# A change to a kernel

A Trainium2 kernel in Tile for eight cores. Each change is traced through the code before it is run; then its result is given, and at the end why.

## The inputs

From the reference program:

~~~python
kernel_name = 'mk_flamingo_gated_d1_seqx_r2_4315b5'
~~~

The reference program's inputs, by name, type and shape, before any split over the cores:

~~~text
x: bfloat16 [2, 2048, 512]
ctx_1024: bfloat16 [2, 154, 512]
g_xattn: bfloat16 [1]
g_ffn: bfloat16 [1]
L0_xattn_W_kv: bfloat16 [512, 1024]
L0_xattn_b_kv: bfloat16 [1024]
L0_xattn_W_o: bfloat16 [512, 512]
L0_xattn_b_o: bfloat16 [512]
L0_ffn_router_w: bfloat16 [512, 8]
L0_ffn_router_b: bfloat16 [8]
L0_ffn_w1: bfloat16 [8, 512, 2048]
L0_ffn_b1: bfloat16 [8, 2048]
L0_ffn_w2: bfloat16 [8, 2048, 512]
L0_ffn_b2: bfloat16 [8, 512]
~~~

## The kernel

This version passes the check below. Lines that stand in the diff are not repeated here, as marked.

~~~python
# ... lines 1 to 3 stand in the diff
from concourse.ap import dram_disjoint_views
BF = mybir.dt.bfloat16
F16 = mybir.dt.float16
F32 = mybir.dt.float32
I32 = mybir.dt.int32
A = mybir.AluOpType
AF = mybir.ActivationFunctionType
AX = mybir.AxisListType
RG = [list(range(8))]
ALL8 = ("core_a", "core_b", "hbm")
NT = 4
H = 16
KV = 154
KP = 160
K = 1024
THR = [0.0, 2.0**-12, 2.0**-9, 2.0**-7, 0.03125, 0.0625, 0.09375, 0.109375, 0.125,
       0.15625, 0.1875, 0.21875, 0.25, 0.3125, 0.375, 0.5]
TOP = 1.0625
def input_shard_spec():
    return {
        "x": ("core_a", ("core_b", "hbm"), None),
        "ctx_1024": ("core_a", None, None),
        "L0_ffn_w1": (ALL8, None, None),
        "L0_ffn_b1": (ALL8, None),
        "L0_ffn_w2": (ALL8, None, None),
        "L0_ffn_b2": (ALL8, None),
# ... lines 30 to 59 stand in the diff
    wkv, bkv = ins["L0_xattn_W_kv"], ins["L0_xattn_b_kv"]
    wo, bo = ins["L0_xattn_W_o"], ins["L0_xattn_b_o"]
# ... lines 62 to 336 stand in the diff
        hi = sb.tile([128, 1], F32, name="hi")
        nc.vector.tensor_tensor(out=hi[:], in0=lo[:], in1=u[:], op=A.add)
        vTf = vT[:].rearrange("p r i -> p (r i)")
        msk = sb.tile([128, 64], BF, name="msk")
# ... lines 341 to 352 stand in the diff
        nc.vector.tensor_tensor(out=pos[:], in0=pos[:], in1=msk[:], op=A.mult)
        slot = sb.tile([128, 32], F32, name="slot")
        nc.vector.tensor_tensor(out=slot[:], in0=pos[:, 0:32], in1=pos[:, 32:64], op=A.add)
        shi = sb.tile([128, 32], F32, name="shi")
        nc.vector.tensor_scalar(out=shi[:], in0=slot[:], scalar1=-16.5, scalar2=1.0 / 32, op0=A.add, op1=A.mult)
        nc.vector.tensor_scalar(out=shi[:], in0=shi[:], scalar1=12582912.0, scalar2=12582912.0,
                                op0=A.add, op1=A.subtract)
        slo = sb.tile([128, 32], F32, name="slo")
        nc.vector.scalar_tensor_tensor(out=slo[:], in0=shi[:], scalar=-32.0, in1=slot[:], op0=A.mult, op1=A.add)
        sl16 = sb.tile([128, 32], F16, name="sl16")
        nc.vector.tensor_scalar(out=sl16[:], in0=slo[:], scalar1=-1.0, scalar2=None, op0=A.add)
        sh16 = sb.tile([128, 32], F16, name="sh16")
# ... lines 365 to 382 stand in the diff
        nc.vector.tensor_reduce(es[:], em[:], axis=AX.X, op=A.add)
        idx = sb.tile([128, 8], I32, name="idx")
        nc.vector.tensor_scalar(out=idx[:], in0=es[:], scalar1=2048.0, scalar2=None, op0=A.add)
        xe = sb.tile([128, 4, K], BF, name="xe", tag="wkvs")
        for g in range(8):
            if g % 4 == 0:
                xg4 = wk.tile([128, 4, 512], BF, name="xg", tag="a0")
# ... lines 390 to 410 stand in the diff
                hp = pp.tile([128, 256], F32, name="mx", bufs=2)
                for c in range(4):
                    nc.tensor.matmul(hp[:], w1s[:, c, 128 * f:128 * f + 128], xe[:, c, 256 * s:256 * s + 256],
                                     start=c == 0, stop=c == 3)
                dst = hT[:, f, 256 * s:256 * s + 256]
                if f % 2 == 0:
                    nc.scalar.activation(dst, hp[:], AF.Relu, bias=b1f[:, f:f + 1])
                else:
                    nc.vector.tensor_scalar(out=dst, in0=hp[:], scalar1=b1f[:, f:f + 1], scalar2=0.0,
                                            op0=A.add, op1=A.max)
        for h in range(2):
            scat = []
            for g in range(8):
                op = pp.tile([128, 256], F32, name="st", bufs=2)
                for f in range(16):
                    nc.tensor.matmul(op[:], hT[:, f, 128 * g:128 * g + 128], w2s[:, f, 256 * h:256 * h + 256],
                                     start=f == 0, stop=f == 15)
                eo = wk.tile([128, 256], BF, name="eo", bufs=8)
                nc.vector.tensor_tensor(out=eo[:], in0=op[:], in1=b2b[:, 256 * h:256 * h + 256], op=A.add)
                si = nc.gpsimd.indirect_dma_start(out=ybuf[h][:, :], out_offset=bass.IndirectOffsetOnAxis(ap=idx[:, g:g + 1], axis=0),
                                             in_=eo[:], in_offset=None)
                tc.declare_no_dep(si.ins, group=f"sc{h}", reason="scatter rows are unique")
                tc.add_to_no_dep_group(f"sc{h}", si.ins)
                scat.append(si.ins.name)
            yin = sb.tile([128, 8, 4, 256], BF, name="yin")
            with tc.collective(replica_groups=RG, shared_outs=[yin[:]], sems=1) as cc:
                n = cc.remote_dma_broadcast_einops(yin[:], ybuf[h][:, :], remote_sem=cc.sems[0],
                                                   rearrange="R (S i p) f -> S p R i f", sizes={"i": 4, "p": 128, "S": 8})
                for nm_ in scat:
                    tc.add_manual_dep(cc.last_trigger.ins, nm_,
                                      mybir.DependencyInfo(mybir.DependencyClass.Sync, mybir.DependencyReason.DATA),
                                      reason="all scatters before the exchange")
# ... lines 443 to 449 stand in the diff
            full = sb.tile([128, 8, NT, 256], BF, name="full", tag="w1s")
            with tc.collective(replica_groups=RG, shared_outs=[full[:]], sems=1) as cc:
                n = cc.remote_dma_broadcast_einops(full[:], fin[:], remote_sem=cc.sems[0],
                                                   repeat="R p i f -> S p R i f")
                cc.wait_inc(cc.sems[0], n, acquire=[full[:]])
            ov = out.rearrange("b s d -> (b s) d").rearrange("(r p) d -> p r d", p=128)
            nc.sync.dma_start(out=ov[:, :, 256 * h:256 * h + 256], in_=full[:].rearrange("p r i f -> p (r i) f"))
~~~

## The check

Each version is built for the chip and then run in the instruction-level simulator with its race detector on. The run must end, and the outputs must be finite and agree with the reference within bounds. A version can fail by a data race, a semaphore race, a deadlock, NaN or inf, wrong values, a read of memory that it has not written, or a refusal by the build. The simulator fills memory that was never written with NaN and refuses most reads of bytes that still belong to an earlier tile. Tile gives a tile its slot at its first write; tiles of one tag take their slots in the order in which the code first writes them, while other ready work may be reordered; a deadlock over slots is found when the kernel is built. The race detector takes semaphore waits and drains, with what follows from them, as order. Queue order serves between TensorE's matmuls and transposes, except in the row-tile case below; on another engine it does not order a compute instruction's write after an earlier compute instruction's read, whatever the distance. It also counts as data races, when nothing orders them, two engines on one PSUM bank and 32-partition quadrant, reads included; two matmuls from different row tiles of one tiling mode into one bank and quadrant; and two Pool instructions in which different Q7 cores both read or both write the same 16 partitions, the cores being counted from each operand's start partition. A wait on an engine's compute instruction covers its earlier compute instructions. Most reads of SBUF or PSUM bytes last written under another tensor's name are refused, padding included.

## Change 1, to the kernel above

~~~diff
--- before.py
+++ after.py
@@ -1,3 +1,4 @@
+import ml_dtypes
 import numpy as np
 import concourse.bass as bass
 from concourse import mybir
@@ -30,30 +31,32 @@
     }
 def _consts():
     p = np.arange(128)
-    parts, off = {}, {}
-    parts["ident"] = np.eye(128)
-    parts["negid"] = -np.eye(128)
-    parts["ltri"] = (p[:, None] < p[None, :]).astype(np.float64) - 1.0
-    parts["ones"] = np.ones((128, 128))
-    parts["hmask"] = (p[:, None] // 32 == np.arange(4)[None, :]) / np.sqrt(32.0)
-    parts["rep32"] = (p[:, None] == (p[None, :] % 32)).astype(np.float64)
-    parts["sel8"] = (p[:, None] == (p[None, :] % 8)).astype(np.float64)
-    parts["e16"] = (p[:, None] // 8 == np.arange(16)[None, :]).astype(np.float64)
-    parts["q4"] = (p[:, None] // 32 == np.arange(4)[None, :]).astype(np.float64)
+    b, h, f = {}, {}, {}
+    b["ident"] = np.eye(128)
+    b["selb"] = (p[:, None] % 32 == 8 * np.arange(4)[None, :])
+    b["selr"] = np.stack([(p[:, None] == 32 * (p[None, :] // 32) + 8 * g) for g in range(4)], axis=1).reshape(128, 512)
+    b["ltri"] = (p[:, None] < p[None, :]).astype(np.float64) - 1.0
+    b["ones"] = np.ones((128, 512))
+    h["rep32"] = (p[:, None] == (p[None, :] % 32))
+    h["e16"] = (p[:, None] // 8 == np.arange(16)[None, :])
+    h["iotav"] = np.tile(np.repeat(np.arange(32.0), 32), (128, 1))
+    h["val"] = np.arange(32)[None, :] * 128.0 + p[:, None] - 2048.0
+    f["ident"] = np.eye(128)
+    f["q4"] = (p[:, None] // 32 == np.arange(4)[None, :])
     thr = np.array(THR)
-    parts["thr0"] = thr[p // 8][:, None]
-    parts["kp"] = (p // 8).astype(np.float64)[:, None]
-    parts["dlo"] = np.tile(np.diff(thr, prepend=0.0), (128, 1))
+    f["thr0"] = thr[p // 8][:, None]
+    f["kp"] = (p // 8)[:, None]
+    f["dlo"] = np.tile(np.diff(thr, prepend=0.0), (128, 1))
     wid = np.append(np.diff(thr), TOP - thr[-1]) / 16.0
-    parts["dw"] = np.tile(np.diff(wid, prepend=0.0), (128, 1))
-    parts["iota32"] = np.tile(np.arange(32.0), (128, 1))
-    parts["val"] = np.arange(32)[None, :] * 128.0 + p[:, None] - 2048.0
-    cols, o = [], 0
-    for k, v in parts.items():
-        off[k] = (o, v.shape[1])
-        o += v.shape[1]
-        cols.append(v)
-    return np.concatenate(cols, axis=1).astype(np.float32), off
+    f["dw"] = np.tile(np.diff(wid, prepend=0.0), (128, 1))
+    packs = []
+    for parts, dt in ((b, ml_dtypes.bfloat16), (h, np.float16), (f, np.float32)):
+        off, o = {}, 0
+        for k, v in parts.items():
+            off[k] = (o, v.shape[1])
+            o += v.shape[1]
+        packs.append((np.concatenate([np.asarray(v, np.float64) for v in parts.values()], axis=1).astype(dt), off))
+    return packs
 def kernel(tc, ins, outs):
     nc = tc.nc
     x, ctx, out = ins["x"], ins["ctx_1024"], outs[0]
@@ -62,275 +65,333 @@
     rw, rb = ins["L0_ffn_router_w"], ins["L0_ffn_router_b"]
     w1, b1 = ins["L0_ffn_w1"], ins["L0_ffn_b1"]
     w2, b2 = ins["L0_ffn_w2"], ins["L0_ffn_b2"]
-    cdata, coff = _consts()
-    cdram = nc.inline_tensor(cdata, name="kconsts")
-    NCOL = cdata.shape[1]
+    (cbd, cbo), (chd, cho), (cfd, cfo) = _consts()
+    cbdr = nc.inline_tensor(cbd, name="kcb")
+    chdr = nc.inline_tensor(chd, name="kch")
+    cfdr = nc.inline_tensor(cfd, name="kcf")
     with tc.sbuf_pool(name="sb", bufs=1) as sb, tc.sbuf_pool(name="wk", bufs=2) as wk, \
             tc.psum_pool(name="pp", bufs=1) as pp, \
             tc.tile_pool(name="dr", bufs=1, space=bass.MemoryType.DRAM) as dp:
+        def ps(shape, tag, dt=F32, bufs=2):
+            return pp.tile(shape, dt, name=tag, bufs=bufs)
+        tpt = pp.tile([128, 2, 512], BF, name="tpt", bufs=1)
+        turn = [0]
+        def half_bank():
+            turn[0] ^= 1
+            return tpt[:, turn[0], :]
+        cx = sb.tile([128, 2, 512], BF, name="cx")
+        nc.sync.dma_start(out=cx[:, 0, :], in_=ctx[0, 0:128, :])
+        nc.scalar.dma_start(out=cx[0:26, 1, :], in_=ctx[0, 128:154, :])
+        idb = sb.tile([128, 128], BF, name="idb")
+        nc.scalar.dma_start(out=idb[:], in_=cbdr[:, 0:128])
         xs = sb.tile([128, NT, 512], BF, name="xs")
-        nc.sync.dma_start(out=xs[:], in_=x.rearrange("b (t p) d -> p (b t) d", p=128))
-        cx = sb.tile([128, 2, 512], BF, name="cx")
-        nc.scalar.dma_start(out=cx[:, 0, :], in_=ctx[0, 0:128, :])
-        nc.scalar.dma_start(out=cx[0:26, 1, :], in_=ctx[0, 128:154, :])
-        cf = sb.tile([128, NCOL], F32, name="cf")
-        nc.scalar.dma_start(out=cf[:], in_=cdram[:, :])
+        xv = x.rearrange("b (t p) d -> p (b t) d", p=128)
+        nc.sync.dma_start(out=xs[:], in_=xv)
+        bkr = sb.tile([1, 1024], BF, name="bkr")
+        nc.scalar.dma_start(out=bkr[:], in_=bkv.rearrange("(o f) -> o f", o=1))
         wkvs = sb.tile([128, 4, 1024], BF, name="wkvs", tag="wkvs")
-        nc.sync.dma_start(out=wkvs[:], in_=wkv.rearrange("(c p) n -> p c n", p=128))
-        bks = sb.tile([128, 4], BF, name="bks")
-        with nc.allow_non_contiguous_dma(reason="small"):
-            for j in range(4):
-                nc.scalar.dma_start(out=bks[32 * j:32 * j + 32, :],
-                                    in_=bkv.rearrange("(g j t d) -> j t d g", j=4, t=2, d=32)[j, 0])
-        bvb = sb.tile([128, 16, 32], BF, name="bvb")
-        nc.scalar.dma_start(out=bvb[:], in_=bkv.rearrange("(o h t d) -> o h t d", o=1, h=16, t=2)[:, :, 1, :].to_broadcast([128, 16, 32]))
-        gx = sb.tile([128, 2], BF, name="gx")
-        nc.scalar.dma_start(out=gx[:, 0:1], in_=ins["g_xattn"].rearrange("(o f) -> o f", o=1).to_broadcast([128, 1]))
-        nc.scalar.dma_start(out=gx[:, 1:2], in_=ins["g_ffn"].rearrange("(o f) -> o f", o=1).to_broadcast([128, 1]))
-        bob = sb.tile([128, 512], BF, name="bob")
-        nc.scalar.dma_start(out=bob[:], in_=bo.rearrange("(o f) -> o f", o=1).to_broadcast([128, 512]))
+        for c in range(2):
+            nc.sync.dma_start(out=wkvs[:, 2 * c:2 * c + 2, :],
+                              in_=wkv[256 * c:256 * c + 256, :].rearrange("(c p) n -> p c n", p=128))
+        NB = cbd.shape[1]
+        cb = sb.tile([128, NB - 128], BF, name="cb")
+        nc.scalar.dma_start(out=cb[:], in_=cbdr[:, 128:NB])
+        gx = sb.tile([1, 2], BF, name="gx")
+        nc.gpsimd.dma_start(out=gx[:, 0:1], in_=ins["g_xattn"].rearrange("(o f) -> o f", o=1))
+        nc.gpsimd.dma_start(out=gx[:, 1:2], in_=ins["g_ffn"].rearrange("(o f) -> o f", o=1))
+        bor = sb.tile([1, 512], BF, name="bor")
+        nc.gpsimd.dma_start(out=bor[:], in_=bo.rearrange("(o f) -> o f", o=1))
+        rbr = sb.tile([1, 8], BF, name="rbr")
+        nc.gpsimd.dma_start(out=rbr[:], in_=rb.rearrange("(o f) -> o f", o=1))
         wos = sb.tile([128, 4, 512], BF, name="wos")
         nc.sync.dma_start(out=wos[:], in_=wo.rearrange("(c p) n -> p c n", p=128))
+        cf = sb.tile([128, cfd.shape[1]], F32, name="cf")
+        nc.sync.dma_start(out=cf[:], in_=cfdr[:, :])
         rws = sb.tile([128, 4, 8], BF, name="rws")
         with nc.allow_non_contiguous_dma(reason="small"):
-            nc.scalar.dma_start(out=rws[:], in_=rw.rearrange("(c p) n -> p c n", p=128))
-        rbb = sb.tile([128, 8], BF, name="rbb")
-        nc.scalar.dma_start(out=rbb[:], in_=rb.rearrange("(o f) -> o f", o=1).to_broadcast([128, 8]))
+            nc.sync.dma_start(out=rws[:], in_=rw.rearrange("(c p) n -> p c n", p=128))
+        b1r = sb.tile([16, 128], BF, name="b1r")
+        nc.sync.dma_start(out=b1r[:], in_=b1[0].rearrange("(c p) -> c p", p=128))
+        b2r = sb.tile([1, 512], BF, name="b2r")
+        nc.sync.dma_start(out=b2r[:], in_=b2[:, :])
+        ch = sb.tile([128, chd.shape[1]], F16, name="ch")
+        nc.sync.dma_start(out=ch[:], in_=chdr[:, :])
         w1s = sb.tile([128, 4, 2048], BF, name="w1s", tag="w1s")
         nc.sync.dma_start(out=w1s[:], in_=w1[0].rearrange("(c p) n -> p c n", p=128))
         w2s = sb.tile([128, 16, 512], BF, name="w2s")
         nc.sync.dma_start(out=w2s[:], in_=w2[0].rearrange("(c p) n -> p c n", p=128))
-        b1s = sb.tile([128, 16], BF, name="b1s")
-        with nc.allow_non_contiguous_dma(reason="small"):
-            nc.scalar.dma_start(out=b1s[:], in_=b1[0].rearrange("(c p) -> p c", p=128))
-        b2b = sb.tile([128, 512], BF, name="b2b")
-        nc.scalar.dma_start(out=b2b[:], in_=b2[:, :].to_broadcast([128, 512]))
+        def cB(k):
+            o, n = cbo[k]
+            return cb[:, o - 128:o - 128 + n]
+        def cH(k, rows=128):
+            o, n = cho[k]
+            return ch[0:rows, o:o + n]
         def c32(k, rows=128):
-            o, n = coff[k]
+            o, n = cfo[k]
             return cf[0:rows, o:o + n]
-        def ccast(k, dt, rows=128):
-            o, n = coff[k]
-            t = sb.tile([rows, n], dt, name=f"c_{k}")
-            nc.gpsimd.tensor_copy(t[:], cf[0:rows, o:o + n])
-            return t
-        idb = ccast("ident", BF)
-        negid = ccast("negid", BF)
-        ltri = ccast("ltri", BF)
-        onesb = ccast("ones", BF)
-        rep32 = ccast("rep32", F16, 32)
-        e16 = ccast("e16", F16)
-        iota32 = ccast("iota32", F16)
-        b1f = sb.tile([128, 16], F32, name="b1f")
-        nc.gpsimd.tensor_copy(b1f[:], b1s[:])
-        bkf = sb.tile([128, 4], F32, name="bkf")
-        nc.gpsimd.tensor_copy(bkf[:], bks[:])
-        tg = sb.tile([128, 2], F32, name="tg")
-        nc.scalar.activation(tg[:], gx[:], AF.Tanh)
+        selb, selr, ltri, ones = cB("selb"), cB("selr").rearrange("p (g m) -> p g m", g=4), cB("ltri"), cB("ones")
+        zt = sb.tile([128, 1024], BF, name="zt")
+        nc.vector.memset(zt[:], 0)
+        warm = sb.tile([1, 1], F32, name="warm")
+        nc.vector.memset(warm[:], 0)
+        nc.scalar.activation(warm[:], warm[:], AF.Exp)
+        one1 = sb.tile([1, 512], BF, name="one1")
+        nc.vector.memset(one1[:], 1.0)
+        onef = sb.tile([1, 128], F32, name="onef")
+        nc.vector.memset(onef[:], 1.0)
         half = sb.tile([128, 1], F32, name="half")
         nc.gpsimd.memset(half[:], -0.5)
-        zt = sb.tile([128, 1024], BF, name="zt")
-        nc.gpsimd.memset(zt[:], 0)
+        mrow = [sb.tile([128, 128], BF, name=f"mrow{i}") for i in range(2)]
+        ktc = sb.tile([128, 4, 4, 32], BF, name="ktc")
+        va0 = sb.tile([128, 16, 33], BF, name="va0")
+        va1 = sb.tile([128, 4, 4, 33], BF, name="va1")
+        nc.gpsimd.memset(ktc[:], 0)
+        for m in mrow:
+            nc.gpsimd.memset(m[:], 0)
+        nc.gpsimd.memset(va0[:, :, 32:33], 1.0)
+        nc.gpsimd.memset(va1[:], 0)
+        for j in range(4):
+            nc.gpsimd.memset(va1[32 * j:32 * j + 26, :, j, 32:33], 1.0)
         ybuf = [dp.tile([4096, 256], BF, name=f"ybuf{h}") for h in range(2)]
         xall = dp.tile([4096, 512], BF, name="xall")
-        xb = sb.tile([128, NT, 512], F32, name="xb", tag="xb")
-        bog = sb.tile([128, 512], F32, name="bog")
-        nc.vector.tensor_scalar(out=bog[:], in0=bob[:], scalar1=tg[:, 0:1], scalar2=None, op0=A.mult)
-        for i in range(NT):
-            nc.gpsimd.tensor_tensor(out=xb[:, i, :], in0=xs[:, i, :], in1=bog[:], op=A.add)
-        def layernorm(dst, src, i):
-            st = wk.tile([128, 6], F32, name="bnst")
+        for h in range(2):
+            for q in range(4):
+                nc.sync.dma_start(out=ybuf[h][1024 * q:1024 * q + 1024, :].rearrange("(a p e) d -> p a (e d)", p=128, a=2),
+                                  in_=zt[:].unsqueeze(1).to_broadcast([128, 2, 1024]))
+        def ln_stats(src, name):
+            st = wk.tile([128, 6], F32, name=name + "st", bufs=4)
             nc.vector.bn_stats(out=st[:], in_=src)
-            mv = wk.tile([128, 2], F32, name="bnmv")
+            mv = wk.tile([128, 2], F32, name=name + "mv", bufs=4)
             nc.vector.bn_aggr(out=mv[:], in_=st[:])
-            ve = wk.tile([128, 1], F32, name="ve")
+            rs = wk.tile([128, 1], F32, name=name + "rs", bufs=4)
+            ve = wk.tile([128, 1], F32, name=name + "ve", bufs=4)
             nc.vector.tensor_scalar(out=ve[:], in0=mv[:, 1:2], scalar1=1e-5, scalar2=None, op0=A.add)
-            rs = wk.tile([128, 1], F32, name="rs")
             nc.gpsimd.tensor_tensor(out=rs[:], in0=ve[:], in1=half[:], op=A.pow)
+            return mv, rs
+        def ln_apply(dst, src, mv, rs):
             nc.vector.tensor_scalar(out=dst, in0=src, scalar1=mv[:, 0:1], scalar2=rs[:, 0:1],
                                     op0=A.subtract, op1=A.mult)
-        def transpose4(dst, src, tag="tp"):
-            t = pp.tile([128, 4, 128], BF, name=tag, bufs=2)
-            for c in range(4):
-                nc.tensor.transpose(t[:, c, :], src[:, 128 * c:128 * c + 128], idb[:])
-            nc.scalar.copy(dst, t[:])
         cxT = sb.tile([128, 4, KP], BF, name="cxT")
-        tcx = pp.tile([128, 4, KP], BF, name="tp", bufs=2)
+        tcx = ps([128, 4, KP], "st", BF)
         for c in range(4):
             nc.tensor.transpose(tcx[:, c, 0:128], cx[:, 0, 128 * c:128 * c + 128], idb[:])
             nc.tensor.transpose(tcx[:, c, 128:154], cx[0:26, 1, 128 * c:128 * c + 128], idb[0:26, 0:26])
         nc.vector.tensor_copy(cxT[:, :, 0:KV], tcx[:, :, 0:KV])
         nc.vector.tensor_copy(cxT[:, :, KV:KP], tcx[:, :, 0:KP - KV])
+        xT = sb.tile([128, NT, 4, 128], BF, name="xT")
+        xn1 = sb.tile([128, NT, 512], BF, name="xn1")
+        lnv = []
+        for i in range(NT):
+            lnv.append(ln_stats(xs[:, i, :], "l1"))
+        for i in range(NT):
+            ln_apply(xn1[:, i, :], xs[:, i, :], *lnv[i])
+            t = ps([128, 4, 128], "av", BF)
+            for c in range(4):
+                nc.tensor.transpose(t[:, c, :], xn1[:, i, 128 * c:128 * c + 128], idb[:])
+            nc.scalar.copy(xT[:, i], t[:])
         wk4 = wkvs[:].rearrange("p c (h t d) -> p c h t d", h=16, t=2)
-        wks = sb.tile([128, 4, 16, 32], BF, name="wks")
-        nc.vector.tensor_copy(wks[:], wk4[:, :, :, 0, :])
-        negr = sb.tile([128, 16, 32], BF, name="negr")
-        nc.gpsimd.tensor_copy(negr[:], negid[:, 0:16].unsqueeze(2).to_broadcast([128, 16, 32]))
-        ktb = sb.tile([128, 4, 4, KP], BF, name="ktb")
-        ktc = sb.tile([128, 4, 4, 32], BF, name="ktc")
-        hm = c32("hmask")
-        for g in range(4):
-            kp = pp.tile([128, 512], F32, name="tp", bufs=2)
-            for c in range(4):
-                nc.tensor.matmul(kp[:, 0:KP], wks[:, c, 4 * g:4 * g + 4, :].rearrange("p h d -> p (h d)"), cxT[:, c, :],
-                                 start=c == 0, stop=c == 3)
-            nc.vector.scalar_tensor_tensor(
-                out=ktb[:, g, :, :], in0=kp[:, 0:KP].unsqueeze(1).to_broadcast([128, 4, KP]),
-                scalar=bkf[:, g:g + 1], in1=hm.unsqueeze(2).to_broadcast([128, 4, KP]),
-                op0=A.add, op1=A.mult)
-            nc.gpsimd.tensor_copy(ktc[:, g, :, :], ktb[:, g, :, 128:160])
-        va0 = sb.tile([128, 16, 33], BF, name="va0")
-        nc.gpsimd.memset(va0[:], 1.0)
-        vp = pp.tile([128, 512], F32, name="tp", bufs=2)
+        bk4 = bkr[:].rearrange("p (h t d) -> p h t d", h=16, t=2)
+        kT = sb.tile([128, 4, KP], BF, name="kT")
+        for g2 in range(2):
+            kp = ps([128, 2, KP], "mx")
+            for gg in range(2):
+                g = 2 * g2 + gg
+                for j in range(4):
+                    h = 4 * g + j
+                    o = kp[32 * j:32 * j + 32, gg, :]
+                    for c in range(4):
+                        nc.tensor.matmul(o, wk4[:, c, h, 0, :], cxT[:, c, :], start=c == 0, stop=False)
+                    nc.tensor.matmul(o, bk4[:, h, 0, :], one1[:, 0:KP], start=False, stop=True)
+            nc.scalar.mul(kT[:, 2 * g2:2 * g2 + 2, :], kp[:], float(1.0 / np.sqrt(32.0)))
+        for j in range(4):
+            r = slice(32 * j, 32 * j + 32)
+            nc.vector.tensor_copy(ktc[r, :, j, :], kT[r, :, 128:160])
+        vp = ps([128, 512], "st")
         for c in range(4):
-            nc.tensor.matmul(vp[:], cxT[:, c, 0:128], wk4[:, c, :, 1, :], start=c == 0, stop=c == 3)
-        nc.vector.tensor_tensor(out=va0[:, :, 0:32], in0=vp[:].rearrange("p (h d) -> p h d", d=32),
-                                in1=bvb[:], op=A.add)
-        va1 = sb.tile([128, 4, 4, 33], BF, name="va1")
-        nc.gpsimd.memset(va1[:], 0)
-        vr = pp.tile([128, 512], F32, name="tp", bufs=2)
+            nc.tensor.matmul(vp[:], cxT[:, c, 0:128], wk4[:, c, :, 1, :], start=c == 0, stop=False)
+        nc.tensor.matmul(vp[:], one1[:, 0:128], bk4[:, :, 1, :], start=False, stop=True)
+        nc.scalar.copy(va0[:, :, 0:32], vp[:].rearrange("p (h d) -> p h d", d=32))
+        vr = ps([128, 512], "st")
         for j in range(4):
             for c in range(4):
                 nc.tensor.matmul(vr[32 * j:32 * j + 32, :], cxT[:, c, 128:160], wk4[:, c, :, 1, :],
-                                 start=c == 0, stop=c == 3)
+                                 start=c == 0, stop=False)
+            nc.tensor.matmul(vr[32 * j:32 * j + 32, :], one1[:, 0:32], bk4[:, :, 1, :], start=False, stop=True)
         vr5 = vr[:].rearrange("p (g j d) -> p g j d", j=4, d=32)
-        bv5 = bvb[:].rearrange("p (g j) d -> p g j d", j=4)
         for j in range(4):
             r = slice(32 * j, 32 * j + 26)
-            nc.vector.tensor_tensor(out=va1[r, :, j, 0:32], in0=vr5[r, :, j, :], in1=bv5[r, :, j, :], op=A.add)
-            nc.vector.memset(va1[r, :, j, 32:33], 1.0)
-        xT = sb.tile([128, NT, 4, 128], BF, name="xT")
-        xn1 = sb.tile([128, NT, 512], BF, name="xn1")
-        for i in range(NT):
-            layernorm(xn1[:, i, :], xs[:, i, :], i)
-            transpose4(xT[:, i], xn1[:, i, :])
+            nc.scalar.copy(va1[r, :, j, 0:32], vr5[r, :, j, :])
+        tgr = sb.tile([1, 2], F32, name="tgr")
+        nc.scalar.activation(tgr[:], gx[:], AF.Tanh)
+        bog = sb.tile([1, 512], BF, name="bog")
+        nc.scalar.mul(bog[:], bor[:], tgr[:, 0:1])
+        tgp = ps([128, 2], "av")
+        nc.tensor.matmul(tgp[:], onef[:], tgr[:], start=True, stop=True)
+        tg = sb.tile([128, 2], F32, name="tg")
+        nc.scalar.copy(tg[:], tgp[:])
         x1 = sb.tile([128, NT, 512], F32, name="x1")
         xn2 = sb.tile([128, NT, 512], BF, name="xn2")
-        sc = sb.tile([128, NT, 8], F32, name="sc")
-        for i in range(NT):
-            mrow = wk.tile([128, 128], BF, name="mrow")
-            nc.gpsimd.memset(mrow[:], 0)
-            h0 = 0
-            while h0 < H:
-                n = min(3, H - h0)
-                mx = pp.tile([128, 512], F32, name="mx", bufs=2)
+        scx = sb.tile([128, NT, 16, 8], F32, name="scx")
+        live = {}
+        GRP = [(0, 3), (3, 3), (6, 3), (9, 3), (12, 2), (14, 2)]
+        def stage_a(i):
+            mr = mrow[i % 2]
+            mo = mr[:].rearrange("p (o r) -> p o r", r=8)
+            for o0, n in GRP:
+                mx = ps([128, 512], "mx")
                 for q in range(n):
-                    h = h0 + q
-                    nc.tensor.matmul(mx[:, q * KV:(q + 1) * KV], xT[:, i, h // 4, :],
-                                     ktb[:, h // 4, h % 4, 0:KV], start=True, stop=True)
-                nc.vector.tensor_reduce(mrow[:, h0:h0 + n],
-                                        mx[:, 0:n * KV].rearrange("p (h k) -> p h k", k=KV),
-                                        axis=AX.X, op=A.max)
-                h0 += n
-            mt = pp.tile([128, 128], BF, name="tp", bufs=2)
-            nc.tensor.transpose(mt[:], mrow[:], idb[:])
+                    j, g = divmod(o0 + q, 4)
+                    r = slice(32 * j, 32 * j + 32)
+                    nc.tensor.matmul(mx[:, q * KV:(q + 1) * KV], xT[r, i, g, :], kT[r, g, 0:KV], start=True, stop=True)
+                nc.vector.tensor_reduce(mo[:, o0:o0 + n, 0], mx[:, 0:n * KV].rearrange("p (h k) -> p h k", k=KV),
+                                        axis=AX.X, op=A.max, negate=True)
+                yield
+            mt = half_bank()[:, 0:128]
+            nc.tensor.transpose(mt, mr[:], idb[:])
             mT = wk.tile([128, 128], BF, name="mT")
-            nc.scalar.copy(mT[:], mt[:])
-            a0 = wk.tile([128, 16, 128], BF, name="a0", tag="a0")
+            nc.scalar.copy(mT[:], mt)
+            live["mT", i] = mT
+            yield
+        def stage_b(i):
+            mT = live["mT", i]
+            a0 = wk.tile([128, 16, 128], BF, name="a0")
             a1 = wk.tile([128, 4, 128], BF, name="a1")
-            s1 = pp.tile([128, 4, 128], F32, name="st", bufs=2)
+            s1 = ps([128, 4, 128], "st")
             for g in range(4):
-                nc.tensor.matmul(s1[:, g, :], ktc[:, g, :, :].rearrange("p j k -> p (j k)"), xT[:, i, g, :], start=True, stop=False)
-                nc.tensor.matmul(s1[:, g, :], negr[:, 4 * g:4 * g + 4, :].rearrange("p j k -> p (j k)"),
-                                 mT[:], start=False, stop=True)
+                nc.tensor.matmul(s1[:, g, :], ktc[:, g, :, :].rearrange("p j k -> p (j k)"), xT[:, i, g, :],
+                                 start=True, stop=False)
+                nc.tensor.matmul(s1[:, g, :], selr[:, g, :], mT[:], start=False, stop=True)
             nc.scalar.activation(a1[:], s1[:], AF.Exp)
+            yield
+            avs = []
             for g in range(4):
-                s0 = pp.tile([128, 4, 128], F32, name="st", bufs=2)
+                s0 = ps([128, 4, 128], "st")
                 for j in range(4):
-                    h = 4 * g + j
-                    nc.tensor.matmul(s0[:, j, :], ktb[:, g, j, 0:128], xT[:, i, g, :], start=True, stop=False)
-                    nc.tensor.matmul(s0[:, j, :], negid[:, h:h + 1].to_broadcast([128, 128]), mT[:],
+                    r = slice(32 * j, 32 * j + 32)
+                    nc.tensor.matmul(s0[:, j, :], kT[r, g, 0:128], xT[r, i, g, :], start=True, stop=False)
+                    nc.tensor.matmul(s0[:, j, :], selb[r, g:g + 1].to_broadcast([32, 128]), mT[r, :],
                                      start=False, stop=True)
                 nc.scalar.activation(a0[:, 4 * g:4 * g + 4, :], s0[:], AF.Exp)
-            av = pp.tile([128, 2, 512], F32, name="av", bufs=1)
-            for g in range(4):
-                b = av[:, g // 2, (g % 2) * 132:(g % 2) * 132 + 132]
-                nc.tensor.matmul(b, a1[:, g, :], va1[:, g, :, :].rearrange("p j d -> p (j d)"),
-                                 start=g % 2 == 0, stop=False, skip_group_check=True)
-            for h in range(H):
-                o = (h % 8) * 33
-                nc.tensor.matmul(av[:, h // 8, o:o + 33], a0[:, h, :], va0[:, h, :],
-                                 start=False, stop=True, skip_group_check=True)
-            av4 = av[:, :, 0:264].rearrange("p b (h d) -> p b h d", d=33)
-            rd = wk.tile([128, 2, 8], F32, name="rd")
-            nc.vector.reciprocal(rd[:], av4[:, :, :, 32])
-            nc.vector.tensor_scalar(out=rd[:], in0=rd[:], scalar1=tg[:, 0:1], scalar2=None, op0=A.mult)
+                yield
+                if g % 2 == 1:
+                    av = ps([128, 264], "av")
+                    for gg in range(2):
+                        nc.tensor.matmul(av[:, gg * 132:gg * 132 + 132], a1[:, g - 1 + gg, :],
+                                         va1[:, g - 1 + gg, :, :].rearrange("p j d -> p (j d)"),
+                                         start=gg == 0, stop=False, skip_group_check=True)
+                    for hh in range(8):
+                        h = 4 * (g - 1) + hh
+                        nc.tensor.matmul(av[:, hh * 33:hh * 33 + 33], a0[:, h, :], va0[:, h, :],
+                                         start=False, stop=True, skip_group_check=True)
+                    avs.append(av)
+            live["av", i] = avs
+            yield
+        def stage_c(i):
             an = wk.tile([128, 512], BF, name="an")
-            nc.vector.tensor_tensor(out=an[:].rearrange("p (b h d) -> p b h d", b=2, d=32),
-                                    in0=av4[:, :, :, 0:32],
-                                    in1=rd[:].unsqueeze(3).to_broadcast([128, 2, 8, 32]), op=A.mult)
+            xp = ps([128, 512], "wo", bufs=1)
+            nc.tensor.matmul(xp[:], idb[:], xs[:, i, :], start=True, stop=False)
+            nc.tensor.matmul(xp[:], one1[:, 0:128], bog[:], start=False, stop=False)
+            for b in range(2):
+                av = live["av", i][b][:].rearrange("p (h d) -> p h d", d=33)
+                rd = wk.tile([128, 8], F32, name="rd")
+                nc.vector.reciprocal(rd[:], av[:, :, 32])
+                nc.vector.scalar_tensor_tensor(
+                    out=an[:, 256 * b:256 * b + 256].rearrange("p (h d) -> p h d", d=32), in0=av[:, :, 0:32],
+                    scalar=tg[:, 0:1], in1=rd[:].unsqueeze(2).to_broadcast([128, 8, 32]), op0=A.mult, op1=A.mult)
+                yield
+            t = half_bank().rearrange("p (c q) -> p c q", c=4)
+            for c in range(4):
+                nc.tensor.transpose(t[:, c, :], an[:, 128 * c:128 * c + 128], idb[:])
             anT = wk.tile([128, 4, 128], BF, name="anT")
-            transpose4(anT[:], an[:])
-            wop = pp.tile([128, 512], F32, name="tp", bufs=2)
-            for c in range(4):
-                nc.tensor.matmul(wop[:], anT[:, c, :], wos[:, c, :], start=c == 0, stop=c == 3)
-            nc.vector.tensor_tensor(out=x1[:, i, :], in0=wop[:], in1=xb[:, i, :], op=A.add)
-            layernorm(xn2[:, i, :], x1[:, i, :], i)
+            nc.scalar.copy(anT[:], t)
+            yield
+            for c in range(4):
+                nc.tensor.matmul(xp[:], anT[:, c, :], wos[:, c, :], start=False, stop=c == 3)
+            nc.scalar.copy(x1[:, i, :], xp[:])
+            yield
+            live["l2", i] = ln_stats(xp[:], "l2")
+            yield
+        def stage_d(i):
+            ln_apply(xn2[:, i, :], x1[:, i, :], *live["l2", i])
+            cc.remote_dma_broadcast_einops(xall[:, :].rearrange("(r i p) f -> r i p f", r=8, i=NT)[:, i], xn2[:, i, :],
+                                           remote_sem=cc.sems[i], repeat="R p f -> S R p f")
+            yield
+            t = half_bank().rearrange("p (c q) -> p c q", c=4)
+            for c in range(4):
+                nc.tensor.transpose(t[:, c, :], xn2[:, i, 128 * c:128 * c + 128], idb[:])
             x2T = wk.tile([128, 4, 128], BF, name="x2T")
-            transpose4(x2T[:], xn2[:, i, :])
-            lg = pp.tile([128, 8], F32, name="tp", bufs=2)
-            for c in range(4):
-                nc.tensor.matmul(lg[:], x2T[:, c, :], rws[:, c, :], start=c == 0, stop=c == 3)
-            lgs = wk.tile([128, 8], F32, name="lgs")
-            nc.vector.tensor_tensor(out=lgs[:], in0=lg[:], in1=rbb[:], op=A.add)
+            nc.scalar.copy(x2T[:], t)
+            yield
+            lg = half_bank().bitcast(F32)[:, 0:8]
+            for c in range(4):
+                nc.tensor.matmul(lg, x2T[:, c, :], rws[:, c, :], start=c == 0, stop=False)
+            nc.tensor.matmul(lg, one1[:, 0:128], rbr[:], start=False, stop=True)
+            yield
             nm = wk.tile([128, 1], F32, name="nm")
-            nc.vector.tensor_reduce(nm[:], lgs[:], axis=AX.X, op=A.max, negate=True)
+            nc.vector.tensor_reduce(nm[:], lg, axis=AX.X, op=A.max, negate=True)
             ex = wk.tile([128, 8], F32, name="ex")
             se = wk.tile([128, 1], F32, name="se")
-            nc.scalar.activation(ex[:], lgs[:], AF.Exp, bias=nm[:, 0:1], accum_out=se[:])
+            nc.scalar.activation(ex[:], lg, AF.Exp, bias=nm[:, 0:1], accum_out=se[:])
+            yield
             nc.vector.reciprocal(se[:], se[:])
-            nc.vector.tensor_scalar(out=sc[:, i, :], in0=ex[:], scalar1=se[:, 0:1], scalar2=None, op0=A.mult)
-        scp = pp.tile([8, 512], F32, name="tp", bufs=2)
+            nc.vector.tensor_scalar(out=scx[:, i], in0=ex[:].unsqueeze(1).to_broadcast([128, 16, 8]),
+                                    scalar1=se[:, 0:1], scalar2=None, op0=A.mult)
+            yield
+        vb = sb.tile([128, 512], F32, name="vb")
+        scT = sb.tile([128, 512], F32, name="scT")
+        with tc.collective(replica_groups=RG, shared_outs=[vb[:], xall[:, :]], sems=5) as cc:
+            for s in range(NT + 3):
+                run = [f(s - k) for k, f in enumerate((stage_a, stage_b, stage_c, stage_d)) if 0 <= s - k < NT]
+                while run:
+                    for gq in list(run):
+                        if next(gq, "end") == "end":
+                            run.remove(gq)
+            scp = ps([128, 512], "st")
+            for i in range(NT):
+                nc.tensor.transpose(scp[:, 128 * i:128 * i + 128], scx[:, i].rearrange("p t e -> p (t e)"), c32("ident"))
+            nc.vector.tensor_copy(scT[:], scp[:])
+            nv = cc.remote_dma_broadcast_einops(vb[:], scT[:], remote_sem=cc.sems[4],
+                                                rearrange="R (t S) f -> S (t R) f", sizes={"t": 16, "S": 8})
+            cc.wait_inc(cc.sems[4], nv, acquire=[vb[:]])
+            for i in range(NT):
+                cc.wait_inc(cc.sems[i], 16, acquire=[xall[:, :].rearrange("(r i p) f -> r i p f", r=8, i=NT)[:, i]])
+        vtp = ps([128, 4, 8], "av")
         for i in range(NT):
-            nc.tensor.transpose(scp[:, 128 * i:128 * i + 128], sc[:, i, :], c32("ident"))
-        scT = sb.tile([8, 512], F32, name="scT")
-        nc.vector.tensor_copy(scT[:], scp[:])
-        vrow = sb.tile([8, 512], F32, name="vrow")
-        with tc.collective(replica_groups=RG, shared_outs=[vrow[:], xall[:, :]], sems=2) as cc:
-            cc.remote_dma_broadcast_einops(vrow[:], scT[:], remote_sem=cc.sems[0], rearrange="R S f -> S R f")
-            n = cc.remote_dma_broadcast_einops(
-                xall[:, :].rearrange("(r i p) f -> r i p f", r=8, i=4), xn2[:],
-                remote_sem=cc.sems[1], repeat="R p i f -> S R i p f")
-            cc.wait_inc(cc.sems[0], 16, acquire=[vrow[:]])
-            cc.wait_inc(cc.sems[1], n, acquire=[xall[:, :]])
-        vb = pp.tile([128, 512], F32, name="st", bufs=2)
-        nc.tensor.matmul(vb[:], c32("sel8", 8), vrow[:], start=True, stop=True)
-        vtp = pp.tile([128, 4, 8], F32, name="tp", bufs=2)
-        for i in range(NT):
-            nc.tensor.transpose(vtp[:, i, :], vrow[:, 128 * i:128 * i + 128], c32("ident", 8)[:, 0:8])
+            nc.tensor.transpose(vtp[:, i, :], vb[0:8, 128 * i:128 * i + 128], c32("ident", 8)[:, 0:8])
         vT = sb.tile([128, 8, 4], F32, name="vT")
         nc.scalar.copy(vT[:], vtp[:].rearrange("p i r -> p r i"))
         junk = sb.tile([128, 512], BF, name="junk")
         thr = c32("thr0")
         lo = u = None
         NPASS = 4
-        for ps in range(NPASS):
-            cnt = sb.tile([128, 1], F16, name=f"cnt{ps}")
+        for it in range(NPASS):
+            cnt = sb.tile([128, 1], F16, name=f"cnt{it}")
             nc.vector.tensor_scalar(out=junk[:], in0=vb[:], scalar1=thr, scalar2=None, op0=A.is_ge,
                                     op1=A.add, accum_out=cnt[:])
-            cp = pp.tile([128, 16], F32, name="tp", bufs=2)
-            nc.tensor.matmul(cp[:], cnt[:].to_broadcast([128, 128]), e16[:], start=True, stop=True)
-            ind = sb.tile([128, 16], F32, name=f"ind{ps}")
-            nlo = sb.tile([128, 1], F32, name=f"lo{ps}")
-            if ps == 0:
-                nu = sb.tile([128, 1], F32, name=f"u{ps}")
+            cp = ps([128, 16], "av")
+            nc.tensor.matmul(cp[:], cnt[:].to_broadcast([128, 128]), cH("e16"), start=True, stop=True)
+            ind = sb.tile([128, 16], F32, name=f"ind{it}")
+            nlo = sb.tile([128, 1], F32, name=f"lo{it}")
+            if it == 0:
+                nu = sb.tile([128, 1], F32, name=f"u{it}")
                 nc.vector.scalar_tensor_tensor(out=ind[:], in0=cp[:], scalar=float(K), in1=c32("dlo"),
                                                op0=A.is_ge, op1=A.mult, accum_out=nlo[:])
                 nc.vector.scalar_tensor_tensor(out=ind[:], in0=cp[:], scalar=float(K), in1=c32("dw"),
                                                op0=A.is_ge, op1=A.mult, accum_out=nu[:])
             else:
-                nm1 = sb.tile([128, 1], F32, name=f"nm{ps}")
+                nm1 = sb.tile([128, 1], F32, name=f"nm{it}")
                 nc.vector.tensor_scalar(out=ind[:], in0=cp[:], scalar1=float(K), scalar2=-1.0, op0=A.is_ge,
                                         op1=A.add, accum_out=nm1[:])
                 nc.vector.scalar_tensor_tensor(out=nlo[:], in0=nm1[:], scalar=u[:, 0:1], in1=lo[:],
                                                op0=A.mult, op1=A.add)
-                nu = sb.tile([128, 1], F32, name=f"u{ps}")
-                if ps < NPASS - 1:
+                nu = sb.tile([128, 1], F32, name=f"u{it}")
+                if it < NPASS - 1:
                     nc.vector.tensor_scalar(out=nu[:], in0=u[:], scalar1=1.0 / 16, scalar2=None, op0=A.mult)
                 else:
                     nu = u
             lo, u = nlo, nu
-            if ps < NPASS - 1:
-                nthr = sb.tile([128, 1], F32, name=f"thr{ps}")
+            if it < NPASS - 1:
+                nthr = sb.tile([128, 1], F32, name=f"thr{it}")
                 nc.vector.scalar_tensor_tensor(out=nthr[:], in0=c32("kp"), scalar=u[:, 0:1], in1=lo[:],
                                                op0=A.mult, op1=A.add)
                 thr = nthr[:, 0:1]
@@ -341,12 +402,12 @@
         nc.vector.tensor_scalar(out=msk[:, 0:32], in0=vTf, scalar1=hi[:, 0:1], scalar2=None, op0=A.is_ge)
         nc.vector.scalar_tensor_tensor(out=msk[:, 32:64], in0=vTf, scalar=lo[:, 0:1], in1=msk[:, 0:32],
                                        op0=A.is_ge, op1=A.subtract)
-        cum = pp.tile([128, 64], F32, name="tp", bufs=2)
-        nc.tensor.matmul(cum[:], ltri[:], msk[:], start=True, stop=True)
-        tot = pp.tile([128, 64], F32, name="tp", bufs=2)
-        nc.tensor.matmul(tot[:], onesb[:], msk[:], start=True, stop=True)
+        cum = ps([128, 64], "av")
+        nc.tensor.matmul(cum[:], ltri, msk[:], start=True, stop=True)
+        tot = ps([128, 64], "av")
+        nc.tensor.matmul(tot[:], ones[:, 0:128], msk[:], start=True, stop=True)
         inc = sb.tile([128, 64], F32, name="inc")
-        nc.vector.tensor_tensor_scan(out=inc[:], data0=onesb[:, 0:64], data1=tot[:], initial=1.0,
+        nc.vector.tensor_tensor_scan(out=inc[:], data0=ones[:, 0:64], data1=tot[:], initial=1.0,
                                      op0=A.mult, op1=A.add)
         pos = sb.tile([128, 64], F32, name="pos")
         nc.vector.tensor_tensor(out=pos[:], in0=cum[:], in1=inc[:], op=A.add)
@@ -365,18 +426,18 @@
         nc.vector.tensor_copy(sh16[:], shi[:])
         ohl = sb.tile([128, 32, 32], F16, name="ohl")
         ohh = sb.tile([128, 32, 32], F16, name="ohh")
-        iob = iota32[:].unsqueeze(1).to_broadcast([128, 32, 32])
-        nc.vector.tensor_tensor(out=ohl[:], in0=iob, in1=sl16[:].unsqueeze(2).to_broadcast([128, 32, 32]), op=A.is_equal)
-        nc.vector.tensor_tensor(out=ohh[:], in0=iob, in1=sh16[:].unsqueeze(2).to_broadcast([128, 32, 32]), op=A.is_equal)
         ohv = sb.tile([128, 32, 32], F16, name="ohv")
-        nc.vector.tensor_tensor(out=ohv[:], in0=ohh[:], in1=c32("val").unsqueeze(2).to_broadcast([128, 32, 32]), op=A.mult)
-        zp = pp.tile([32, 32], F32, name="tp", bufs=2)
+        iov = cH("iotav").rearrange("p (v c) -> p v c", c=32)
+        nc.vector.tensor_tensor(out=ohh[:], in0=iov, in1=sh16[:].unsqueeze(1).to_broadcast([128, 32, 32]), op=A.is_equal)
+        nc.vector.tensor_tensor(out=ohv[:], in0=ohh[:], in1=cH("val").unsqueeze(1).to_broadcast([128, 32, 32]), op=A.mult)
+        nc.vector.tensor_tensor(out=ohl[:], in0=iov, in1=sl16[:].unsqueeze(1).to_broadcast([128, 32, 32]), op=A.is_equal)
+        zp = ps([32, 32], "av")
         for c in range(32):
-            nc.tensor.matmul(zp[:], ohl[:, c, :], ohv[:, c, :], start=c == 0, stop=c == 31)
+            nc.tensor.matmul(zp[:], ohl[:, :, c], ohv[:, :, c], start=c == 0, stop=c == 31)
         zs = sb.tile([32, 32], F16, name="zs")
         nc.vector.tensor_copy(zs[:], zp[:])
-        ep = pp.tile([128, 8, 4], F32, name="tp", bufs=2)
-        nc.tensor.matmul(ep[:].rearrange("p g q -> p (g q)"), rep32[:], zs[:], start=True, stop=True)
+        ep = ps([128, 8, 4], "av")
+        nc.tensor.matmul(ep[:].rearrange("p g q -> p (g q)"), cH("rep32", 32), zs[:], start=True, stop=True)
         em = sb.tile([128, 8, 4], F32, name="em")
         nc.vector.tensor_tensor(out=em[:], in0=ep[:], in1=c32("q4").unsqueeze(1).to_broadcast([128, 8, 4]), op=A.mult)
         es = sb.tile([128, 8], F32, name="es")
@@ -390,21 +451,25 @@
             xg = xg4[:, g % 4, :]
             nc.gpsimd.indirect_dma_start(out=xg, out_offset=None, in_=xall[:, :],
                                          in_offset=bass.IndirectOffsetOnAxis(ap=idx[:, g:g + 1], axis=0))
-            t = pp.tile([128, 4, 128], BF, name="tp", bufs=2)
+            t = ps([128, 4, 128], "av", BF)
             for c in range(4):
                 nc.tensor.transpose(t[:, c, :], xg[:, 128 * c:128 * c + 128], idb[:])
             nc.vector.tensor_copy(xe[:, :, 128 * g:128 * g + 128], t[:])
-        for h in range(2):
-            for q in range(8):
-                nc.sync.dma_start(out=ybuf[h][512 * q:512 * q + 512, :].rearrange("(p a) d -> p (a d)", p=128),
-                                  in_=zt[:])
         scg = sb.tile([128, NT, 8], F32, name="scg")
-        nc.gpsimd.tensor_scalar(out=scg[:], in0=sc[:], scalar1=tg[:, 1:2], scalar2=None, op0=A.mult)
-        dg = sb.tile([128, NT, 8, 128], BF, name="dg", tag="xb")
+        nc.gpsimd.tensor_scalar(out=scg[:], in0=scx[:, :, 0, :], scalar1=tg[:, 1:2], scalar2=None, op0=A.mult)
+        dg = sb.tile([128, NT, 8, 128], BF, name="dg")
         for i in range(NT):
             for e in range(8):
                 nc.gpsimd.tensor_scalar(out=dg[:, i, e, :], in0=idb[:], scalar1=scg[:, i, e:e + 1],
                                         scalar2=None, op0=A.mult)
+        bp = ps([128, 16], "av", BF)
+        nc.tensor.transpose(bp[:], b1r[:], idb[0:16, 0:16])
+        b1f = sb.tile([128, 16], F32, name="b1f")
+        nc.scalar.copy(b1f[:], bp[:])
+        b2p = ps([128, 512], "av")
+        nc.tensor.matmul(b2p[:], one1[:, 0:128], b2r[:], start=True, stop=True)
+        b2b = sb.tile([128, 512], BF, name="b2b")
+        nc.scalar.copy(b2b[:], b2p[:])
         hT = sb.tile([128, 16, K], BF, name="hT")
         for s in range(4):
             for f in range(16):
@@ -443,7 +508,7 @@
                 cc.wait_inc(cc.sems[0], n, acquire=[yin[:]])
             fin = sb.tile([128, NT, 256], BF, name=f"fin{h}")
             for i in range(NT):
-                cpz = pp.tile([128, 256], F32, name="av", bufs=1)
+                cpz = ps([128, 256], "av")
                 for e in range(8):
                     nc.tensor.matmul(cpz[:], dg[:, i, e, :], yin[:, e, i, :], start=e == 0, stop=e == 7)
                 nc.vector.tensor_tensor(out=fin[:, i, :], in0=cpz[:], in1=x1[:, i, 256 * h:256 * h + 256], op=A.add)
~~~

### Trace

1. Hunks in diff order.
- Import of `ml_dtypes`; `_consts` now gives three packs (bf16, fp16, fp32) with new selectors `selb`, `selr`, `iotav`.
- Prologue: new loads `idb`, `cb`, `ch`, `bkr`, `bor`, `rbr`, `b1r`, `b2r`; memsets of `mrow`, `ktc`, `va0`, `va1`; zero fill of `ybuf` moved up.
- PSUM tags become `tpt` (1), `st` (2), `av` (2), `mx` (2), `wo` (1).
- K projection: `ktb`, masked to 128 rows, is replaced by `kT`, which keeps four heads stacked in 32-row bands.
- The attention loop becomes the generators `stage_a` to `stage_d`, interleaved; the exchange of `xn2` goes per tile over `cc.sems[0..3]`, the scores over `cc.sems[4]`.
- Threshold search: `vb` moves to SBUF; slot one-hots are laid out transposed.
- `b1f` and `b2b` are made by PE; `dg` loses its tag; `cpz` uses `av` with two slots.

2. Constants. The maximum of order index o goes to `mo[:, o0:o0 + n, 0]`, which is column 8·o of `mrow`. With o = 4j+g the column is 32j+8g. After the transpose, `mT` has that value in row 32j+8g. `selb` has a one where p % 32 = 8g, so `selb[r, g:g+1]` with `mT[r, :]` picks row 32j+8g. `selr` names row 32·(m//32)+8g for the tail. `negate=True` supplies the sign. The values are consistent.

3. PSUM space. `tpt` is 2·512·2 = 2048 bytes, one bank. `kp` is 2·160·4 = 1280 bytes and `av` 264·4 = 1056 bytes. Banks: 1 + 2 + 2 + 2 + 1 = 8, exactly the eight there are. The printed users of `mx` and `st` in the FFN keep bufs=2, so no tag grows.

4. Can the `av` slots deadlock? In round s, `stage_c(s-2)` reads both older `av` tiles before its first two yields. `stage_b(s-1)` first writes a new `av` after three yields. The reads are therefore traced before the slots are asked for again. `mT` has two slots: `stage_a(s)` writes one while `stage_b(s-1)` holds the other. No cycle there. `wo` has one slot, last read by `ln_stats(xp[:], "l2")`, and `stage_c` of the next tile comes in a later round.

5. Does `tpt` collide, with PE writing one half while ScalarE reads the other? Both halves belong to one tensor in one bank, and Tile serializes two engines on one bank within a tensor. That pair is ordered by a semaphore.

6. Row tiles in `stage_a`. The lines are `r = slice(32 * j, 32 * j + 32)` and `nc.tensor.matmul(mx[:, q * KV:(q + 1) * KV], xT[r, i, g, :], kT[r, g, 0:KV], start=True, stop=True)`. The contraction is now 32 rows, starting at partition 32j.
- Group (0,3): o = 0, 1, 2, all j = 0: one row tile.
- Group (3,3): o = 3 gives j = 0, g = 3; o = 4 and 5 give j = 1, g = 0 and 1. The first matmul reads partitions 0-31, the next two 32-63.
- Group (6,3): o = 6, 7 with j = 1, then o = 8 with j = 2.
- Groups (9,3), (12,2) and (14,2): j = 2, then 3, with (9,3) covering o = 9, 10, 11, all j = 2; the last two are all j = 3.
So two of six groups mix row tiles. The output is `mx`, 128 partitions by 154 columns each, hence all four quadrants of one bank: 3·154·4 = 1848 bytes.

7. Does anything order o = 3 before o = 4? Both are TensorE instructions on disjoint columns of one tile, so there is no data dependency to wait on. The row position follows from where the operands start in SBUF, and matmuls in distinct row groups run concurrently, starting about 4 ns apart, as the Trainium skill on TensorE states. Its PSUM page says that different row tiles may not access one bank at the same time, that software must synchronise them, and that two such writes into one bank × quadrant raise the collision. Tile gives queue order alone to two TensorE instructions, which is not enough across row tiles.

8. The same in `stage_b`: `nc.tensor.matmul(s0[:, j, :], kT[r, g, 0:128], xT[r, i, g, :], start=True, stop=False)` for j = 0..3. The `s0` tile is 4·128·4 = 2048 bytes, one bank, with 128 output partitions. For g = 0: j = 0 uses rows 0-31, then the `selb[r, ...]` matmul on rows 0-31, then j = 1 rows 32-63, and so on to 96-127. Four row tiles of one mode write one bank, all quadrants, on every g and every i. Nothing separates them. The removed code contracted over all 128 partitions of the masked `ktb`, so its matmuls were not row tiles at all.

9. Could the column-tiled writes be faulty as well? `kp[32 * j:32 * j + 32, gg, :]` puts each j in its own quadrant, and the contraction is the full 128 rows, so different j do not share a quadrant. The bias matmul with K = 1 starts at partition 0, as the full one does. No clash of start row there.

10. Pool memsets: `nc.gpsimd.memset(va1[:], 0)` starts at partition 0, so core 2 writes partitions 32-47. `nc.gpsimd.memset(va1[32 * j:32 * j + 26, :, j, 32:33], 1.0)` with j = 1 starts at 32, so with cores counted from the start partition core 0 writes 32-47. Two cores write one group of 16 partitions. Whether Tile places a wait for this write after write on one engine is not seen; it remains a second possible race of the same kind.

11. Remaining places. `lg` is 8 fp32 columns in a half of `tpt` (1024 bytes), legal after the bitcast. `vb[0:8]` holds t = 0 for the eight ranks, so `vtp` gets the right rows. `cc.wait_inc(cc.sems[i], 16, ...)` replaces a count returned by the call with a constant; the removed code also used 16 for a broadcast, but the call's return is not printed. `dg` adds 8 KiB where `xb` (8 KiB) leaves, so SBUF barely moves.

12. Weighing: steps 6 and 8 hold on every schedule, since the matmuls stand side by side on TensorE without a wait, and `stage_a` meets it in tile 0 at its second group. Step 10 could add an earlier report of the same class. The forecast is a data race over a PSUM bank between row tiles.

Verdict before the run: it fails with a data race (chance of passing: 5 in 100).

### Result

The version failed with a data race.

~~~text
concourse.bass_interp.WorkerRaceCondition: Worker process crashed during simulation: 1 (exit code 1), 2 (exit code 1), 3 (exit code 1), 4 (exit code 1), 5 (exit code 1), 6 (exit code 1), 7 (exit code 1), 8 (exit code 1)
Worker 1 raised bass_rust.PsumBankConflict: PSUM bank conflict (core 0): PE WRITE(mx_395) and the earlier PE WRITE(mx_395) both use PSUM bank 6, partitions 0-31, and nothing orders them: the earlier instruction is PE instruction #270 and engine PE is only synchronized with PE instructions through #218. PSUM collision: two Tensor Engine matmuls from different row tiles (stationary operands at SBUF partitions 0 and 32, tiling mode 32x128) write the same PSUM bank quadrant (partitions 0-127 and 0-127) without ordering. The PE array runs different row tiles of one tiling mode concurrently; on trn2 [cut]
Prior Instruction I-396 :  PE Matmult out=[dt.float32@mx_395_set:[[512, 128], [1, 154]]] in=[dt.bfloat16@kT_253_set+480:[[640, 32], [1, 154]], dt.bfloat16@xT_191_set+384:[[2048, 32], [1, 128]]] start_tensor_calc=True stop_tensor_calc=True tile_size=(32, 128) tile_position=(0, 0) ldweights=False  layer=timed_kernel
Current Instruction I-397 :  PE Matmult out=[dt.float32@mx_395_set+154:[[512, 128], [1, 154]]] in=[dt.bfloat16@kT_253_set+20480:[[640, 32], [1, 154]], dt.bfloat16@xT_191_set+65536:[[2048, 32], [1, 128]]] start_tensor_calc=True stop_tensor_calc=True tile_size=(32, 128) tile_position=(32, 0) ldweights=False  layer=timed_kernel
Prior Instruction Traceback:
File "kernel.py", line 347, in kernel
if next(gq, "end") == "end":
File "kernel.py", line 245, in stage_a
nc.tensor.matmul(mx[:, q * KV:(q + 1) * KV], xT[r, i, g, :], kT[r, g, 0:KV], start=True, stop=True)
~~~

## Trying a fix

Steps 6 and 7 found it: I-396 is o = 3 (columns 0-153, position (0, 0)), I-397 is o = 4 (offset 154, position (32, 0)), both in `mx_395`, bank 6. Step 8 names the same slip in `s0`. Here each `mx` and `s0` tile is to hold heads of one j.

~~~diff
--- before.py
+++ after.py
@@ -234,5 +234,5 @@
         scx = sb.tile([128, NT, 16, 8], F32, name="scx")
         live = {}
-        GRP = [(0, 3), (3, 3), (6, 3), (9, 3), (12, 2), (14, 2)]
+        GRP = [(2 * k, 2) for k in range(8)]
         def stage_a(i):
             mr = mrow[i % 2]
@@ -265,24 +265,25 @@
             yield
             avs = []
-            for g in range(4):
+            a0g = a0[:].rearrange("p (g j) q -> p g j q", j=4)
+            for j in range(4):
+                r = slice(32 * j, 32 * j + 32)
                 s0 = ps([128, 4, 128], "st")
-                for j in range(4):
-                    r = slice(32 * j, 32 * j + 32)
-                    nc.tensor.matmul(s0[:, j, :], kT[r, g, 0:128], xT[r, i, g, :], start=True, stop=False)
-                    nc.tensor.matmul(s0[:, j, :], selb[r, g:g + 1].to_broadcast([32, 128]), mT[r, :],
+                for g in range(4):
+                    nc.tensor.matmul(s0[:, g, :], kT[r, g, 0:128], xT[r, i, g, :], start=True, stop=False)
+                    nc.tensor.matmul(s0[:, g, :], selb[r, g:g + 1].to_broadcast([32, 128]), mT[r, :],
                                      start=False, stop=True)
-                nc.scalar.activation(a0[:, 4 * g:4 * g + 4, :], s0[:], AF.Exp)
+                nc.scalar.activation(a0g[:, :, j, :], s0[:], AF.Exp)
                 yield
-                if g % 2 == 1:
-                    av = ps([128, 264], "av")
-                    for gg in range(2):
-                        nc.tensor.matmul(av[:, gg * 132:gg * 132 + 132], a1[:, g - 1 + gg, :],
-                                         va1[:, g - 1 + gg, :, :].rearrange("p j d -> p (j d)"),
-                                         start=gg == 0, stop=False, skip_group_check=True)
-                    for hh in range(8):
-                        h = 4 * (g - 1) + hh
-                        nc.tensor.matmul(av[:, hh * 33:hh * 33 + 33], a0[:, h, :], va0[:, h, :],
-                                         start=False, stop=True, skip_group_check=True)
-                    avs.append(av)
+            for b in range(2):
+                av = ps([128, 264], "av")
+                for gg in range(2):
+                    nc.tensor.matmul(av[:, gg * 132:gg * 132 + 132], a1[:, 2 * b + gg, :],
+                                     va1[:, 2 * b + gg, :, :].rearrange("p j d -> p (j d)"),
+                                     start=gg == 0, stop=False, skip_group_check=True)
+                for hh in range(8):
+                    h = 8 * b + hh
+                    nc.tensor.matmul(av[:, hh * 33:hh * 33 + 33], a0[:, h, :], va0[:, h, :],
+                                     start=False, stop=True, skip_group_check=True)
+                avs.append(av)
             live["av", i] = avs
             yield
~~~

Each `mx` and `s0` tile now meets one row tile, and a bank changes row tile only after its reader has released the slot. The strided write keeps `a0` in head order, so `av` gets the same values. Eight groups move `mt` to the ninth step, where no `lg` awaits its read; banks stay at 8. The first run stopped early, so a fault in the exchange, the later stages or the Pool memsets may still be hidden. Chance of passing: 70 in 100.

The patched version passed the check.

The pass confirms that one row tile per `mx` and `s0` bank clears the reported race and brings out no second fault; the patched version was not run on a chip. The patch cures the fault: the packed 32-row heads stay. It gives up the three-head groups (eight reductions in place of six) and the first `av` halfway through the `s0` tiles; both now follow the fourth. Neither hunk was tested alone.

## Why change 1 failed

The deciding rule, from the Trainium skill's PSUM page: different row tiles of one tiling mode may not write one bank and quadrant at the same time, and software has to synchronise them; queue order is not enough. Before the change these score matmuls contracted over all 128 partitions of `ktb`, so queue order served. A chip is harmed: that page measured error 1004 from four fp32 columns per matmul; here there are 154.

The trace in hindsight. Steps 6 and 7 decided it. Step 8's `s0` case was not reported by a run, since the first run stopped in `stage_a`; the patch mended it on the code alone.

Step 9 holds: each j of `kp` writes its own quadrant, and the bias matmul starts at row 0. The patched version keeps those lines.

Step 10's possible race is not borne out: the patched version keeps those `va1` memsets unaltered and passed. Step 11's doubt about the constant 16 closes: a `repeat=` push adds 2 from each of eight senders, 16 in all (it would be 32 for a Shared destination), and the patched version keeps the 16 for `xall`.

To carry over. When a masked full-height contraction is cut into 32-row operand slices, list the operands' start partition for every matmul that writes each PSUM bank and 32-partition quadrant, and check that no bank and quadrant gets two row tiles of one tiling mode without a wait between them.
